# A change to a kernel

A Trainium2 kernel in raw Bass. Each change is traced through the code before it is run; then its result is given, and at the end why.

## The inputs

From the reference program:

~~~python
kernel_name = 'mk_cond_resid_d4_seqx_r8_055f47'
~~~

The reference program's inputs, by name, type and shape:

~~~text
x: float32 [8, 128, 512]
itok_B_2_6: int32 [8]
itok_B_1_7: int32 [8]
itok_B_0_23: int32 [8]
itok_Bx16_0_63: int32 [8, 16]
itok_B_207_1644: int32 [8]
L0_cond_W_gate: float32 [1376, 512]
L0_cond_W_up: float32 [1376, 512]
L0_cond_W_down: float32 [512, 1376]
L0_cond_A_gate: float32 [1, 16, 16, 512]
L0_cond_B_gate: float32 [1, 16, 1376, 16]
L0_cond_A_up: float32 [1, 16, 16, 512]
L0_cond_B_up: float32 [1, 16, 1376, 16]
L0_cond_A_down: float32 [1, 16, 16, 1376]
L0_cond_B_down: float32 [1, 16, 512, 16]
L1_cond_weight: float32 [512, 512]
L1_cond_bias: float32 [512]
L1_cond_lora_a_weights: float32 [8, 16, 512]
L1_cond_lora_b_weights: float32 [8, 512, 16]
L1_cond_scaling_factors: float32 [8]
L2_cond_W: float32 [512, 512]
L2_cond_b: float32 [512]
L2_cond_lora_As: float32 [32, 512, 16]
L2_cond_lora_Bs: float32 [32, 16, 512]
L3_cond_Wq: float32 [4096, 512]
L3_cond_Wk: float32 [1024, 512]
L3_cond_Wv: float32 [1024, 512]
L3_cond_Wo: float32 [512, 4096]
L3_cond_q_norm_w: float32 [128]
L3_cond_k_norm_w: float32 [128]
L3_cond_k_cache: float32 [64, 32, 8, 128]
L3_cond_v_cache: float32 [64, 32, 8, 128]
~~~

## The kernel

This version passes the check below. Parts that the changes do not touch are left out, as marked.

~~~python
from contextlib import ExitStack
import numpy as np
import concourse.bass as bass
from concourse import mybir
F32 = mybir.dt.float32
I32 = mybir.dt.int32
ALU = mybir.AluOpType
ACT = mybir.ActivationFunctionType
AX = mybir.AxisListType
P = 128
B, S, H = 8, 128, 512
KT = H // P
R = 16
F = 1376
FT = -(-F // P)
# ... lines 16 to 19 left out
BLK = 4
NBLK = B // BLK
TB = BLK * S
D, HQ, HK = 128, 32, 8
REP = HQ // HK
PAGES, PSIZE, NPP = 64, 32, 16
L = NPP * PSIZE
LT = L // P
NK = L + S
JT = NK // P
G = 2
NPAIR = HK // G
HP = G * REP
NH = HP + G
SCALE0, SCALE2 = 0.5, 2.0
SCALE = 1.0 / float(np.sqrt(D))
# ... lines 36 to 41 stand in the diff
        self.sem, self.base, self.n = sem, base, 0
    def inc(self, ins):
        self.n += 1
        return ins.then_inc(self.sem, 1)
    def value(self, back=0):
        return self.base + (self.n - back)
def build_program(nc, a):
    x, out = a["x"], a["out"]
    x_scratch = nc.dram_tensor("x3_transposed", [B, P, KT * S], F32).ap()
    ctx = ExitStack()
    with ctx:
        def sem(name):
            return ctx.enter_context(nc.semaphore(name))
        def tensor(scope, name, shape, dt=F32):
            return scope.enter_context(nc.sbuf_tensor(name, shape, dt))
        bank = [ctx.enter_context(nc.psum_tensor(f"bank{i}", [P, 512], F32)) for i in range(2)]
        wide = [ctx.enter_context(nc.psum_tensor(f"wide{i}", [P, 1024], F32)) for i in range(2)]
        tail = [ctx.enter_context(nc.psum_tensor(f"tail{i}", [P, 512], F32)) for i in range(2)]
        ident = tensor(ctx, "ident", [P, P])
        lane = tensor(ctx, "lane", [P, 1], I32)
        lane_f = tensor(ctx, "lane_f", [P, 1])
# ... lines 63 to 70 left out
        seqlens = tensor(ctx, "seqlens", [P, B], I32)
# ... lines 72 to 78 left out
        row_d = tensor(ctx, "row_d", [P, B], I32)
        row_o = tensor(ctx, "row_o", [P, B], I32)
        row_i = tensor(ctx, "row_i", [P, B, KT], I32)
# ... lines 82 to 87 stand in the diff
        s_rows = sem("rows_ready")
        s_scale = sem("scale_gathered")
# ... lines 90 to 157 left out
        for raw_t, wait, dst in ((w1_raw, s_w1, w1T), (w2_raw, s_w2, w2T)):
# ... lines 159 to 173 left out
        with nc.Block() as block:
# ... lines 175 to 255 left out
            def _(dve):
                step = Count(s_dve)
                def then(ins):
                    step.inc(ins)
                    dve.wait_ge(s_dve, step.value())
# ... lines 261 to 288 left out
                v.tensor_scalar(mask2[:, :], hot16[:, :], SCALE2, None, ALU.mult).then_inc(s_rows, 1)
# ... lines 290 to 305 left out
        s_xs = sem("xT_stored")
        s_gu = sem("gate_up_full")
        s_si = sem("silu_ready")
        s_act = sem("act_ready")
        s_yf = sem("layer_out_full")
        s_x1 = sem("x_updated")
        s_res = sem("bias_added")
        m_full = [sem(f"xpose_full{i}") for i in range(2)]
        m_free = [sem(f"xpose_free{i}") for i in range(2)]
        NXT = 4
        NA, NB_ = 2 * NXT, 2 * NXT + 5
        NY = 3 * BLK
# ... lines 318 to 321 left out
        with nc.Block() as block:
            @block.sync
            def _(sp):
# ... lines 325 to 346 stand in the diff
                with pe.Fori(0, NBLK) as t:
# ... lines 348 to 354 stand in the diff
                            for i in range(BLK):
                                last = nc.tensor.transpose(bank[k % 2][:, i * S:(i + 1) * S], xb[:, i, k * P:(k + 1) * P], ident[:, :])
                            full[k % 2].inc(last)
                        begin(0)
                        begin(1)
                    def lora_rows(aT, rhs, rows):
                        begin(1)
                        for k, n in enumerate(rows):
# ... lines 363 to 369 stand in the diff
                        y.inc(nc.tensor.matmul(yb[:, :], lora[:, i * S:(i + 1) * S], loraB[:, :], start=False, stop=True))
                    pe.wait_ge(s_x, t * 16 + 16)
                    transpose_x()
                    lora_rows(lambda k, n: agT[:, k, :], xT, [P] * KT)
# ... lines 374 to 398 stand in the diff
                with act.Fori(0, NBLK) as t:
                    full = Count(m_full[0], t * NA)
                    def copy_x():
                        for k in range(0, KT, 2):
# ... lines 403 to 413 stand in the diff
            @block.vector
            def _(dve):
                v = nc.vector
                with dve.Fori(0, NBLK) as t:
                    full = Count(m_full[1], t * NB_)
                    y = Count(s_yf, t * NY)
                    def arrive():
                        full.n += 1
                        dve.wait_ge(m_full[1], full.value())
                    def copy_x():
                        for k in range(1, KT, 2):
                            arrive()
                            v.tensor_copy(xT[:, k, :], bank[1][:, :]).then_inc(m_free[1], 1)
                    def mask_rows(dst, mask):
                        arrive()
                        v.tensor_tensor(dst[:, :].rearrange("p (b c) -> p b c", b=BLK), bank[1][:, :].rearrange("p (b c) -> p b c", b=BLK),
                                        mask[:, bass.ds(t * BLK, BLK)].rearrange("p (b o) -> p b o", o=1).to_broadcast([P, BLK, S]),
                                        ALU.mult).then_inc(m_free[1], 1)
                    def update(i, base):
# ... lines 433 to 439 stand in the diff
                    for j, n in enumerate(FROWS):
                        dve.wait_ge(s_si, t * FT + j + 1)
                        v.tensor_tensor(actT[0:n, j, :], silu[0:n, j % 2, :], up_bank(j)[0:n, :], ALU.mult).then_inc(s_act, 1)
# ... lines 443 to 445 left out
                    for n, mask in enumerate((mask1, mask2)):
                        copy_x()
                        mask_rows(tg, mask)
                        dve.wait_ge(s_res, t * 2 + n + 1)
# ... lines 450 to 457 stand in the diff
    wo_raw = tensor(ctx, "wo_raw", [P, KT, QW])
    wqT = tensor(ctx, "wqT", [P, KT, QW])
    wkvT = tensor(ctx, "wkvT", [P, KT, 2 * G * D])
    woT = tensor(ctx, "woT", [P, HP, H])
    xTb = tensor(ctx, "xTb", [P, KT, S])
    k_raw = tensor(ctx, "k_raw", [P, LT, G * D])
    vt = tensor(ctx, "vt", [P, JT, G * D])
    rows_now = tensor(ctx, "rows_now", [P, LT], I32)
    qk = tensor(ctx, "qk", [P, NH, D])
    ra = tensor(ctx, "ra", [P, NH, D])
    rb = tensor(ctx, "rb", [P, NH, D])
    qT = tensor(ctx, "qT", [P, G, REP * S])
    kT = tensor(ctx, "kT", [P, G, NK])
    sm = tensor(ctx, "sm", [P, 2, NK])
    pr = tensor(ctx, "pr", [P, HP, NK])
    prT = tensor(ctx, "prT", [P, G, JT, REP * S])
    oT = tensor(ctx, "oT", [P, G, REP * S])
    rope = tensor(ctx, "rope", [P, B, 2, 2, D])
    trig = prT[:, 0, 0:4, :].rearrange("p c (b d) -> p c b d", b=B)
    normw = tensor(ctx, "normw", [P, 2, D])
    freq = tensor(ctx, "freq", [P, D // 2])
    pos = tensor(ctx, "pos", [P, B])
    seq_f = tensor(ctx, "seq_f", [P, B])
    key_no = tensor(ctx, "key_no", [P, NK])
    bias = tensor(ctx, "bias", [P, NK])
    ss = tensor(ctx, "ss", [P, NH])
    var = tensor(ctx, "var", [P, NH])
    rs = tensor(ctx, "rs", [P, NH])
    nt = tensor(ctx, "nt", [P, NH])
    mx = tensor(ctx, "mx", [P, HP])
    nm = tensor(ctx, "nm", [P, HP])
    den = tensor(ctx, "den", [P, HP])
    rden = tensor(ctx, "rden", [P, HP])
    tick = tensor(ctx, "tick", [P, 3])
    s_in = sem("norm_weights_loaded")
    s_w = sem("pair_weights_loaded")
    s_xt = sem("xTb_loaded")
    s_k = sem("cached_keys_loaded")
    s_v = sem("cached_values_loaded")
    s_rowsnow = sem("rows_now_ready")
    s_rowskv = sem("pair_rows_ready")
    s_carry = sem("pool_waits_carried")
    s_keyno = sem("key_numbers_made")
    s_trig = sem("angles_ready")
    s_sincos = sem("sines_ready")
    s_step = sem("dve_step3")
    s_kc = sem("new_keys_copied")
    s_sq = sem("squares_ready")
    s_rope = sem("rotated")
    s_sfull = sem("scores_full")
    s_sfree = sem("scores_masked")
    s_nm = sem("negative_max_ready")
    s_exp = sem("exp_done")
    s_rden = sem("denominator_ready")
    s_p = sem("probs_ready")
    s_pv = sem("values_summed")
    s_o = sem("values_copied")
# ... lines 515 to 526 stand in the diff
        for t in range(2 * G):
            yield [wkv_raw[:, t, k * P:(k + 1) * P] for k in range(KT)], wkvT[:, :, t * P:(t + 1) * P]
        for h in range(HP):
            yield [wo_raw[:, t, h * D:(h + 1) * D] for t in range(KT)], woT[:, h, :].rearrange("p (t c) -> p t c", t=KT)
    k_rows = a["L3_cond_k_cache"].rearrange("a s (e g) d -> (a s e) (g d)", g=G)
# ... lines 532 to 550 stand in the diff
            nc.gpsimd.memset(tick[:, 1:3], 0.0).then_inc(s_keyno, 1)
# ... lines 552 to 561 stand in the diff
                nc.gpsimd.dma_start(wkv_raw[:, G:2 * G, :], a["L3_cond_Wv"][bass.ds(pair * (G * D), G * D)].rearrange("(t p) h -> p t h", p=P)).then_inc(s_w, 16)
# ... lines 563 to 581 stand in the diff
                                                     bass.IndirectOffsetOnAxis(ap=rows_now[:, t:t + 1], axis=0)).then_inc(s_v, 16)
# ... lines 583 to 662 stand in the diff
            act.wait_ge(s_trig, 1)
# ... lines 664 to 724 stand in the diff
            step = Count(s_step)
            def then(ins):
                step.inc(ins)
                dve.wait_ge(s_step, step.value())
# ... lines 729 to 735 stand in the diff
            c1 = np.float32(6.28125)
            c2 = np.float32(np.floor((TWO_PI - float(c1)) * 2.0 ** 21) / 2.0 ** 21)
# ... lines 738 to 751 stand in the diff
            for i in range(2):
                w1 = normw[:, i:i + 1, 0:half].to_broadcast([P, B, half])
# ... lines 754 to 757 left out
                last = v.tensor_tensor(rope[:, :, i, 1, half:D], sin, w1, ALU.mult)
            then(last)
# ... lines 760 to 844 stand in the diff
          "L0_cond_W_gate", "L0_cond_W_up", "L0_cond_W_down", "L0_cond_A_gate", "L0_cond_B_gate", "L0_cond_A_up",
# ... lines 846 to 860 left out
~~~

## The check

Each version is built for the chip and then run in the instruction-level simulator with its race detector on. The run must end, and the outputs must be finite and agree with the reference within bounds. A version can fail by a data race, a semaphore race, a deadlock, NaN or inf, wrong values, a read of memory that it has not written, or a refusal by the build. The simulator fills memory that was never written with NaN and refuses most reads of bytes that still belong to an earlier tile.

## Change 1, to the kernel above

~~~diff
--- before.py
+++ after.py
@@ -36,6 +36,7 @@
 THETA, EPS = 10000.0, 1e-6
 NEG = -1e30
 TWO_PI = 2.0 * np.pi
+FIRST = 1
 ROUND = 1.5 * 2.0 ** 23
 class Count:
     def __init__(self, sem, base=0):
@@ -82,6 +83,7 @@
         row_kv = tensor(ctx, "row_kv", [P, B * LT], I32)
         kv_f = tensor(ctx, "kv_f", [P, B * LT])
         scale1 = tensor(ctx, "scale1", [P, 1])
+        prime = tensor(ctx, "prime", [P, 16])
         x_acc = tensor(ctx, "x_acc", [P, B, H])
         s_const = sem("constants_made")
         s_small = sem("small_loaded")
@@ -325,22 +327,25 @@
                 for t in range(NBLK):
                     if t:
                         sp.wait_ge(s_xa, t)
+                        sp.wait_ge(s_xs, t * (16 * BLK))
                     sp.dma_start(xb[:, :, :], x[t * BLK:(t + 1) * BLK].rearrange("b p h -> p b h")).then_inc(s_x, 16)
-                    sp.wait_ge(m_free[0], (t + 1) * NA)
-                    sp.wait_ge(m_free[1], (t + 1) * NB_)
+                    sp.wait_ge(m_free[0], (t + 1) * NA + FIRST)
+                    sp.wait_ge(m_free[1], (t + 1) * NB_ + FIRST)
                     for i in range(BLK):
                         sp.dma_start(x_scratch[t * BLK + i].rearrange("p (k c) -> p k c", k=KT),
                                      xT[:, :, i * S:(i + 1) * S]).then_inc(s_xs, 16)
                 sp.wait_ge(s_xs, 16 * B)
             @block.gpsimd
             def _(pool):
+                for i, primed in enumerate((m_free[0], m_free[1], s_act, s_x1)):
+                    nc.gpsimd.memset(prime[:, i:i + 1], 0.0).then_inc(primed, FIRST)
                 with pool.Fori(0, NBLK) as t:
                     for n, bias in enumerate((bias1, bias2)):
-                        pool.wait_ge(s_x1, t * NY + BLK * (n + 1))
+                        pool.wait_ge(s_x1, t * NY + BLK * (n + 1) + FIRST)
                         for i in range(BLK):
                             last = nc.gpsimd.tensor_tensor(xres[:, i, :], xb[:, i, :], bias[:, :], ALU.add)
                         last.then_inc(s_res, 1)
-                    pool.wait_ge(s_x1, t * NY + NY)
+                    pool.wait_ge(s_x1, t * NY + NY + FIRST)
                     nc.gpsimd.tensor_copy(x_acc[:, bass.ds(t * BLK, BLK), :], xb[:, :, :]).then_inc(s_xa, 1)
             @block.tensor
             def _(pe):
@@ -348,7 +353,7 @@
                     full = [Count(m_full[0], t * NA), Count(m_full[1], t * NB_)]
                     y = Count(s_yf, t * NY)
                     def begin(i):
-                        pe.wait_ge(m_free[i], full[i].value())
+                        pe.wait_ge(m_free[i], full[i].value() + FIRST)
                     def transpose_x():
                         for k in range(KT):
                             begin(k % 2)
@@ -363,7 +368,7 @@
                             last = nc.tensor.matmul(bank[1][:, :], aT(k, n), rhs[0:n, k, :], start=(k == 0), stop=(k == len(rows) - 1))
                         full[1].inc(last)
                     def layer_out(i, lhs, rhs, rows, lora, loraB):
-                        pe.wait_ge(s_x1, y.value(1) if y.n else y.value())
+                        pe.wait_ge(s_x1, (y.value(1) if y.n else y.value()) + FIRST)
                         yb = tail[y.n % 2]
                         for k, n in enumerate(rows):
                             nc.tensor.matmul(yb[:, :], lhs[0:n, k, i * S:(i + 1) * S], rhs[0:n, k, :], start=(k == 0), stop=False)
@@ -374,25 +379,25 @@
                     lora_rows(lambda k, n: auT[:, k, :], xT, [P] * KT)
                     begin(1)
                     for j, n in enumerate(FROWS):
-                        pe.wait_ge(s_act, t * FT + max(j - 1, 0))
+                        pe.wait_ge(s_act, t * FT + max(j - 1, 0) + FIRST)
                         for w, tl, bT, dst in ((wgT, tg, bgT, gate_bank(j)), (wuT, tu, buT, up_bank(j))):
                             for k in range(KT):
                                 nc.tensor.matmul(dst[0:n, :], w[:, k, j * P:j * P + n], xT[:, k, :], start=(k == 0), stop=False)
                             last = nc.tensor.matmul(dst[0:n, :], bT[:, j * P:j * P + n], tl[:, :], start=False, stop=True)
                         last.then_inc(s_gu, 1)
-                    pe.wait_ge(s_act, t * FT + FT)
+                    pe.wait_ge(s_act, t * FT + FT + FIRST)
                     lora_rows(lambda k, n: adT[0:n, k, :], actT, FROWS)
                     begin(1)
                     for i in range(BLK):
                         layer_out(i, actT, wdT, FROWS, td, bdT)
                     for n, (aT, w, bT) in enumerate(((a1T, w1T, b1T), (a2T, w2T, b2T))):
-                        pe.wait_ge(s_x1, y.value())
+                        pe.wait_ge(s_x1, y.value() + FIRST)
                         transpose_x()
                         lora_rows(lambda k, m: aT[:, k].rearrange("p b r -> p (b r)") if aT is a2T else aT[:, k, :], xT, [P] * KT)
                         begin(1)
                         for i in range(BLK):
                             layer_out(i, xT, w, [P] * KT, tg, bT)
-                    pe.wait_ge(s_x1, y.value())
+                    pe.wait_ge(s_x1, y.value() + FIRST)
                     transpose_x()
             @block.scalar
             def _(act):
@@ -403,11 +408,10 @@
                             full.n += 1
                             act.wait_ge(m_full[0], full.value())
                             nc.scalar.copy(xT[:, k, :], bank[0][:, :]).then_inc(m_free[0], 1)
-                    act.wait_ge(s_xs, t * (16 * BLK))
                     copy_x()
                     for j, n in enumerate(FROWS):
                         act.wait_ge(s_gu, t * FT + j + 1)
-                        act.wait_ge(s_act, t * FT + max(j - 1, 0))
+                        act.wait_ge(s_act, t * FT + max(j - 1, 0) + FIRST)
                         nc.scalar.activation(silu[0:n, j % 2, :], gate_bank(j)[0:n, :], ACT.Silu).then_inc(s_si, 1)
                     for _ in range(NXT - 1):
                         copy_x()
@@ -433,7 +437,6 @@
                         y.n += 1
                         dve.wait_ge(s_yf, y.value())
                         v.tensor_tensor(xb[:, i, :], tail[(y.n - 1) % 2][:, :], base[:, i, :], ALU.add).then_inc(s_x1, 1)
-                    dve.wait_ge(s_xs, t * (16 * BLK))
                     copy_x()
                     mask_rows(tg, mask0)
                     mask_rows(tu, mask0)
@@ -450,8 +453,8 @@
                         for i in range(BLK):
                             update(i, xres)
                     copy_x()
-        build_attention(nc, a, ctx, tensor, sem, bank, wide, tail, ident, lane_f, seqlens, row_kv, x_acc, x_scratch, out)
-def build_attention(nc, a, ctx, tensor, sem, bank, wide, tail, ident, lane_f, seqlens, row_kv, x_acc, x_scratch, out):
+        build_attention(nc, a, ctx, tensor, sem, bank, wide, tail, ident, lane_f, seqlens, row_kv, prime, x_acc, x_scratch, out)
+def build_attention(nc, a, ctx, tensor, sem, bank, wide, tail, ident, lane_f, seqlens, row_kv, prime, x_acc, x_scratch, out):
     QW = HP * D
     wq_raw = tensor(ctx, "wq_raw", [P, HP, H])
     wkv_raw = tensor(ctx, "wkv_raw", [P, 2 * G, H])
@@ -515,12 +518,13 @@
     s_y = sem("out_share_full")
     s_yadd = sem("out_share_added")
     s_out = sem("out_stored")
+    t_full = [sem(f"probs_transposed{i}") for i in range(2)]
+    t_free = [sem(f"probs_copied{i}") for i in range(2)]
     c_full = [sem(f"chunk_full{i}") for i in range(2)]
     c_free = [sem(f"chunk_free{i}") for i in range(2)]
-    WCH = HP + 2 * G + HP
-    UCH = 8 + G * JT
-    assert WCH % 2 == 0 and UCH % 2 == 0
-    WC, UC = WCH // 2, UCH // 2
+    WC = (HP + 2 * G + HP) // 2
+    FRONT, BACK = (5, 4), (1, 1)
+    PAIRC = [WC + B * (FRONT[i] + BACK[i]) for i in range(2)]
     def weight_jobs():
         for t in range(HP):
             yield [wq_raw[:, t, k * P:(k + 1) * P] for k in range(KT)], wqT[:, :, t * P:(t + 1) * P]
@@ -532,19 +536,29 @@
     v_rows = a["L3_cond_v_cache"].rearrange("a s (e g) d -> (a s e) (g d)", g=G)
     def unit(pair, b):
         return pair * B + b
-    def chunk_base(pair, b):
-        return pair * (WC + B * UC) + b * UC + WC
+    def uses(i, pair, b):
+        if isinstance(b, int) and b == 0:
+            return pair * PAIRC[i] + WC
+        return pair * PAIRC[i] + (b - 1) * (FRONT[i] + BACK[i]) + (WC + FRONT[i])
+    def turns(eng, pair, turn):
+        turn(pair, 0, True, False)
+        with eng.Fori(0, B - 1) as last:
+            turn(pair, last + 1, True, True)
+        turn(pair, B, False, True)
     with nc.Block() as block:
         @block.sync
         def _(sp):
             sp.dma_start(normw[:, 0, :], a["L3_cond_q_norm_w"].rearrange("(o d) -> o d", o=1).to_broadcast([P, D])).then_inc(s_in, 16)
             sp.dma_start(normw[:, 1, :], a["L3_cond_k_norm_w"].rearrange("(o d) -> o d", o=1).to_broadcast([P, D])).then_inc(s_in, 16)
             sp.dma_start(freq[:, :], a["inv_freq"].rearrange("(o d) -> o d", o=1).to_broadcast([P, D // 2])).then_inc(s_in, 16)
-            sp.wait_ge(s_yadd, NPAIR * B)
+            sp.wait_ge(s_yadd, NPAIR * B + FIRST)
             sp.dma_start(out.rearrange("b p h -> p b h"), x_acc[:, :, :]).then_inc(s_out, 16)
             sp.wait_ge(s_out, 16)
         @block.gpsimd
         def _(pool):
+            for i, primed in enumerate((s_rowskv, s_sq, s_sfull, s_pv, s_carry, c_free[0], c_free[1], t_free[0], t_free[1],
+                                        s_sfree, s_o, s_yadd, s_rope, s_p)):
+                nc.gpsimd.memset(prime[:, i:i + 1], 0.0).then_inc(primed, FIRST)
             nc.gpsimd.iota(key_no[:, 0:L], [[1, L]], base=0, channel_multiplier=0,
                            allow_small_or_imprecise_dtypes=True).then_inc(s_keyno, 1)
             nc.gpsimd.memset(key_no[:, L:NK], -1.0).then_inc(s_keyno, 1)
@@ -552,10 +566,10 @@
             pool.wait_ge(s_keyno, 3)
             NCARRY = 1 + 3 * B
             def carry(n):
-                pool.wait_ge(s_carry, n)
+                pool.wait_ge(s_carry, n + FIRST)
                 nc.gpsimd.tensor_tensor(tick[:, 2:3], tick[:, 1:2], tick[:, 1:2], ALU.add).then_inc(s_carry, 1)
             with pool.Fori(0, NPAIR) as pair:
-                pool.wait_ge(s_sq, pair * (B * G))
+                pool.wait_ge(s_sq, pair * (B * G) + FIRST)
                 carry(pair * NCARRY)
                 nc.gpsimd.dma_start(wq_raw[:, :, :], a["L3_cond_Wq"][bass.ds(pair * QW, QW)].rearrange("(t p) h -> p t h", p=P)).then_inc(s_w, 16)
                 nc.gpsimd.dma_start(wkv_raw[:, 0:G, :], a["L3_cond_Wk"][bass.ds(pair * (G * D), G * D)].rearrange("(t p) h -> p t h", p=P)).then_inc(s_w, 16)
@@ -563,19 +577,19 @@
                 nc.gpsimd.dma_start(wo_raw[:, :, :], a["L3_cond_Wo"][:, bass.ds(pair * QW, QW)].rearrange("(t p) e -> p t e", p=P)).then_inc(s_w, 16)
                 with pool.Fori(0, B) as b:
                     u = unit(pair, b)
-                    pool.wait_ge(s_sq, u * G)
+                    pool.wait_ge(s_sq, u * G + FIRST)
                     carry(pair * NCARRY + b * 3 + 1)
                     nc.gpsimd.dma_start(xTb[:, :, :].rearrange("p k c -> p (k c)"),
                                         x_scratch[bass.ds(b, 1)].rearrange("o p n -> (o p) n")).then_inc(s_xt, 16)
-                    pool.wait_ge(s_rowskv, pair)
+                    pool.wait_ge(s_rowskv, pair + FIRST)
                     nc.gpsimd.tensor_copy(rows_now[:, :], row_kv[:, bass.ds(b * LT, LT)]).then_inc(s_rowsnow, 1)
-                    pool.wait_ge(s_sfull, u * HP)
+                    pool.wait_ge(s_sfull, u * HP + FIRST)
                     pool.wait_ge(s_rowsnow, u + 1)
                     carry(pair * NCARRY + b * 3 + 2)
                     for t in range(LT):
                         nc.gpsimd.indirect_dma_start(k_raw[:, t, :], None, k_rows,
                                                      bass.IndirectOffsetOnAxis(ap=rows_now[:, t:t + 1], axis=0)).then_inc(s_k, 16)
-                    pool.wait_ge(s_pv, u * G)
+                    pool.wait_ge(s_pv, u * G + FIRST)
                     carry(pair * NCARRY + b * 3 + 3)
                     for t in range(LT):
                         nc.gpsimd.indirect_dma_start(vt[:, t, :], None, v_rows,
@@ -583,80 +597,106 @@
                     pool.wait_ge(s_v, (u + 1) * (16 * LT))
         @block.tensor
         def _(pe):
+            def turn(pair, b, front, back):
+                n, u = unit(pair, b), unit(pair, b - 1)
+                full = [Count(c, uses(i, pair, b)) for i, c in enumerate(c_full)]
+                def begin(i):
+                    pe.wait_ge(c_free[i], full[i].value() + FIRST)
+                def project(i, w, width):
+                    begin(i)
+                    for k in range(KT):
+                        last = nc.tensor.matmul(bank[i][:, 0:width], xTb[:, k, :], w[:, k, :], start=(k == 0), stop=(k == KT - 1))
+                    full[i].inc(last)
+                def transposes(i, pieces):
+                    begin(i)
+                    for c, piece in enumerate(pieces):
+                        last = nc.tensor.transpose(bank[i][:, c * P:(c + 1) * P], piece, ident[:, :])
+                    full[i].inc(last)
+                def probs_of(g, j):
+                    return [pr[:, g * REP + i, j * P:(j + 1) * P] for i in range(REP)]
+                def probs_wide(g, w):
+                    pe.wait_ge(s_p, u * HP + (g + 1) * REP + FIRST)
+                    pe.wait_ge(t_free[w], u * G + g + FIRST)
+                    for c, piece in enumerate(probs_of(g, 2 * w) + probs_of(g, 2 * w + 1)):
+                        last = nc.tensor.transpose(wide[w][:, c * P:(c + 1) * P], piece, ident[:, :])
+                    last.then_inc(t_full[w], 1)
+                def values(g, w):
+                    pe.wait_ge(t_free[w], u * G + g + 1 + FIRST)
+                    for j in (2 * w, 2 * w + 1):
+                        nc.tensor.matmul(tail[g][:, :], vt[:, j, g * D:(g + 1) * D], prT[:, g, j, :], start=(j == 0), stop=False)
+                def values_new(g, i):
+                    begin(i)
+                    j = JT - 1
+                    nc.tensor.matmul(tail[g][:, :], vt[:, j, g * D:(g + 1) * D], prT[:, g, j, :], start=False, stop=True).then_inc(s_pv, 1)
+                def score(h):
+                    if h < 2:
+                        pe.wait_ge(t_free[h], n * G + FIRST)
+                        pe.wait_ge(s_sfree, n * HP + FIRST)
+                    else:
+                        pe.wait_ge(s_sfree, n * HP + (h - 1) + FIRST)
+                    g, i = h // REP, h % REP
+                    q = qT[:, g, i * S:(i + 1) * S]
+                    nc.tensor.matmul(wide[h % 2][:, 0:L], q, kT[:, g, 0:L], start=True, stop=True)
+                    nc.tensor.matmul(wide[h % 2][:, L:NK], q, kT[:, g, L:NK], start=True, stop=True).then_inc(s_sfull, 1)
+                if front:
+                    begin(0)
+                    begin(1)
+                    pe.wait_ge(s_xt, n * 16 + 16)
+                    project(0, wkvT[:, :, 0:G * D], G * D)
+                    project(1, wqT[:, :, 0:REP * D], REP * D)
+                if back:
+                    pe.wait_ge(s_sfree, u * HP + HP + FIRST)
+                    probs_wide(0, 0)
+                    probs_wide(0, 1)
+                    transposes(1, probs_of(0, JT - 1))
+                if front:
+                    project(0, wqT[:, :, REP * D:QW], REP * D)
+                if back:
+                    pe.wait_ge(s_yadd, u + FIRST)
+                    pe.wait_ge(s_v, u * (16 * LT) + 16 * LT)
+                    values(0, 0)
+                    probs_wide(1, 0)
+                    values(0, 1)
+                    probs_wide(1, 1)
+                    values_new(0, 1)
+                    transposes(0, probs_of(1, JT - 1))
+                if front:
+                    pe.wait_ge(s_k, n * (16 * LT) + 16 * LT)
+                    transposes(1, [k_raw[:, t, 0:D] for t in range(LT)])
+                if back:
+                    pe.wait_ge(s_o, u * G + FIRST)
+                    values(1, 0)
+                    values(1, 1)
+                    values_new(1, 0)
+                if front:
+                    transposes(0, [k_raw[:, t, D:2 * D] for t in range(LT)])
+                    project(0, wkvT[:, :, G * D:2 * G * D], G * D)
+                if back:
+                    for h in range(HP):
+                        if h % REP == 0:
+                            pe.wait_ge(s_o, u * G + h // REP + 1 + FIRST)
+                        last = nc.tensor.matmul(tail[0][:, :], oT[:, h // REP, (h % REP) * S:(h % REP + 1) * S], woT[:, h, :],
+                                                start=(h == 0), stop=(h == HP - 1))
+                    last.then_inc(s_y, 1)
+                if front:
+                    pe.wait_ge(s_rope, n * G + 1 + FIRST)
+                    transposes(1, [ra[:, i, :] for i in range(REP)])
+                    transposes(0, [ra[:, REP + i, :] for i in range(G)])
+                    pe.wait_ge(s_rope, n * G + 2 + FIRST)
+                    transposes(1, [ra[:, REP + G + i, :] for i in range(REP)])
+                    begin(0)
+                    begin(1)
+                    for h in range(HP):
+                        score(h)
             with pe.Fori(0, NPAIR) as pair:
-                full = [Count(c, pair * (WC + B * UC)) for c in c_full]
+                full = [Count(c, pair * PAIRC[i]) for i, c in enumerate(c_full)]
                 pe.wait_ge(s_w, pair * 64 + 64)
                 for i, (pieces, _) in enumerate(weight_jobs()):
-                    pe.wait_ge(c_free[i % 2], full[i % 2].value())
+                    pe.wait_ge(c_free[i % 2], full[i % 2].value() + FIRST)
                     for c, piece in enumerate(pieces):
                         last = nc.tensor.transpose(bank[i % 2][:, c * P:(c + 1) * P], piece, ident[:, :])
                     full[i % 2].inc(last)
-                with pe.Fori(0, B) as b:
-                    u = unit(pair, b)
-                    full = [Count(c, chunk_base(pair, b)) for c in c_full]
-                    def begin(i):
-                        pe.wait_ge(c_free[i], full[i].value())
-                    def project(i, w):
-                        begin(i)
-                        for k in range(KT):
-                            last = nc.tensor.matmul(bank[i][:, :], xTb[:, k, :], w[:, k, :], start=(k == 0), stop=(k == KT - 1))
-                        full[i].inc(last)
-                        return last
-                    def transposes(i, pieces):
-                        begin(i)
-                        for c, piece in enumerate(pieces):
-                            last = nc.tensor.transpose(bank[i][:, c * P:(c + 1) * P], piece, ident[:, :])
-                        full[i].inc(last)
-                        return last
-                    def score(h):
-                        if h < 2:
-                            pe.wait_ge(s_sfree, u * HP)
-                        else:
-                            pe.wait_ge(s_sfree, u * HP + (h - 1))
-                        g, i = h // REP, h % REP
-                        q = qT[:, g, i * S:(i + 1) * S]
-                        nc.tensor.matmul(wide[h % 2][:, 0:L], q, kT[:, g, 0:L], start=True, stop=True)
-                        nc.tensor.matmul(wide[h % 2][:, L:NK], q, kT[:, g, L:NK], start=True, stop=True).then_inc(s_sfull, 1)
-                    begin(0)
-                    begin(1)
-                    pe.wait_ge(s_xt, u * 16 + 16)
-                    project(0, wkvT)
-                    project(1, wqT[:, :, 0:REP * D])
-                    project(0, wqT[:, :, REP * D:QW])
-                    pe.wait_ge(s_k, (u + 1) * (16 * LT))
-                    transposes(1, [k_raw[:, t, 0:D] for t in range(LT)])
-                    transposes(0, [k_raw[:, t, D:2 * D] for t in range(LT)])
-                    pe.wait_ge(s_rope, u * G + 1)
-                    transposes(1, [ra[:, i, :] for i in range(REP)])
-                    transposes(0, [ra[:, REP + i, :] for i in range(G)])
-                    begin(0)
-                    begin(1)
-                    for h in range(REP):
-                        score(h)
-                    pe.wait_ge(s_rope, u * G + 2)
-                    transposes(1, [ra[:, REP + G + i, :] for i in range(REP)])
-                    begin(1)
-                    for h in range(REP, HP):
-                        score(h)
-                    for g in range(G):
-                        pe.wait_ge(s_p, u * HP + (g + 1) * REP)
-                        for j in range(JT):
-                            transposes((g * JT + j) % 2, [pr[:, g * REP + i, j * P:(j + 1) * P] for i in range(REP)])
-                        begin(0)
-                        begin(1)
-                        pe.wait_ge(s_o, u * G + g)
-                        if g == 0:
-                            pe.wait_ge(s_v, (u + 1) * (16 * LT))
-                        for j in range(JT):
-                            last = nc.tensor.matmul(tail[0][:, :], vt[:, j, g * D:(g + 1) * D], prT[:, g, j, :], start=(j == 0), stop=(j == JT - 1))
-                        last.then_inc(s_pv, 1)
-                    pe.wait_ge(s_yadd, u)
-                    for h in range(HP):
-                        if h % REP == 0:
-                            pe.wait_ge(s_o, u * G + h // REP + 1)
-                        last = nc.tensor.matmul(tail[1][:, :], oT[:, h // REP, (h % REP) * S:(h % REP + 1) * S], woT[:, h, :],
-                                                start=(h == 0), stop=(h == HP - 1))
-                    last.then_inc(s_y, 1)
+                turns(pe, pair, turn)
         @block.scalar
         def _(act):
             ac = nc.scalar
@@ -664,61 +704,71 @@
             for i in range(2):
                 last = ac.activation(trig[:, 2 + i, :, :], trig[:, i, :, :], ACT.Sin)
             last.then_inc(s_sincos, 1)
+            def turn(pair, b, front, back):
+                n, u = unit(pair, b), unit(pair, b - 1)
+                full0 = Count(c_full[0], uses(0, pair, b))
+                def arrive():
+                    full0.n += 1
+                    act.wait_ge(c_full[0], full0.value())
+                def squares(h0, m):
+                    for h in range(h0, h0 + m):
+                        last = ac.activation(ra[:, h, :], qk[:, h, :], ACT.Square, accum_out=ss[:, h:h + 1])
+                    last.then_inc(s_sq, 1)
+                def copy_probs(g):
+                    act.wait_ge(t_full[0], u * G + g + 1)
+                    ac.copy(prT[:, g, 0:2, :], wide[0][:, :].rearrange("p (j c) -> p j c", j=2)).then_inc(t_free[0], 1)
+                def copy_values(g):
+                    act.wait_ge(s_pv, u * G + g + 1 + FIRST)
+                    ac.copy(oT[:, g, :], tail[g][:, :]).then_inc(s_o, 1)
+                def exponential(h):
+                    act.wait_ge(s_nm, n * HP + h + 1)
+                    if h % REP == 0:
+                        act.wait_ge(s_pv, n * G + FIRST)
+                    ac.activation(pr[:, h, :], sm[:, h % 2, :], ACT.Exp, bias=nm[:, h:h + 1], scale=SCALE,
+                                  accum_out=den[:, h:h + 1]).then_inc(s_exp, 1)
+                def normalise(h):
+                    act.wait_ge(s_rden, n * HP + h + 1)
+                    ac.activation(pr[:, h, :], pr[:, h, :], ACT.Copy, scale=rden[:, h:h + 1]).then_inc(s_p, 1)
+                if front:
+                    arrive()
+                    act.wait_ge(s_rope, n * G + FIRST)
+                    ac.copy(qk[:, REP:REP + G, :], bank[0][:, 0:G * D].rearrange("p (h d) -> p h d", d=D)).then_inc(c_free[0], 1)
+                if back:
+                    copy_probs(0)
+                if front:
+                    act.wait_ge(c_free[0], full0.value() + FIRST)
+                    act.wait_ge(c_free[1], uses(1, pair, b) + 1 + FIRST)
+                    squares(0, REP + G)
+                    arrive()
+                    ac.copy(qk[:, REP + G:NH, :], bank[0][:, :].rearrange("p (h d) -> p h d", d=D)).then_inc(c_free[0], 1)
+                    act.wait_ge(c_free[0], full0.value() + FIRST)
+                    squares(REP + G, REP)
+                if back:
+                    copy_probs(1)
+                    copy_values(0)
+                    arrive()
+                    ac.copy(prT[:, 1, JT - 1, :], bank[0][:, :]).then_inc(c_free[0], 1)
+                    copy_values(1)
+                if front:
+                    arrive()
+                    ac.copy(kT[:, 1, 0:L], bank[0][:, :]).then_inc(c_free[0], 1)
+                    arrive()
+                    ac.copy(vt[:, LT, :], bank[0][:, 0:G * D]).then_inc(c_free[0], 1)
+                    arrive()
+                    ac.copy(kT[:, :, L:NK], bank[0][:, 0:G * S].rearrange("p (g c) -> p g c", g=G)).then_inc(c_free[0], 1)
+                    for h in range(HP):
+                        exponential(h)
+                        if h:
+                            normalise(h - 1)
+                    normalise(HP - 1)
             with act.Fori(0, NPAIR) as pair:
-                full = Count(c_full[0], pair * (WC + B * UC))
+                full = Count(c_full[0], pair * PAIRC[0])
                 for i, (_, dst) in enumerate(weight_jobs()):
                     if i % 2 == 0:
                         full.n += 1
                         act.wait_ge(c_full[0], full.value())
                         ac.copy(dst, bank[0][:, :].rearrange("p (t c) -> p t c", t=KT)).then_inc(c_free[0], 1)
-                with act.Fori(0, B) as b:
-                    u = unit(pair, b)
-                    full0 = Count(c_full[0], chunk_base(pair, b))
-                    def arrive():
-                        full0.n += 1
-                        act.wait_ge(c_full[0], full0.value())
-                    def squares(h0, n):
-                        for h in range(h0, h0 + n):
-                            last = ac.activation(ra[:, h, :], qk[:, h, :], ACT.Square, accum_out=ss[:, h:h + 1])
-                        last.then_inc(s_sq, 1)
-                    arrive()
-                    act.wait_ge(s_rope, u * G)
-                    ac.copy(qk[:, REP:REP + G, :], bank[0][:, 0:G * D].rearrange("p (h d) -> p h d", d=D)).then_inc(s_kc, 1)
-                    ac.copy(vt[:, LT, :], bank[0][:, G * D:2 * G * D]).then_inc(c_free[0], 1)
-                    act.wait_ge(s_kc, u + 1)
-                    act.wait_ge(c_free[1], chunk_base(pair, b) + 1)
-                    squares(0, REP + G)
-                    arrive()
-                    ac.copy(qk[:, REP + G:NH, :], bank[0][:, :].rearrange("p (h d) -> p h d", d=D)).then_inc(c_free[0], 1)
-                    act.wait_ge(c_free[0], full0.value())
-                    squares(REP + G, REP)
-                    arrive()
-                    ac.copy(kT[:, 1, 0:L], bank[0][:, :]).then_inc(c_free[0], 1)
-                    arrive()
-                    ac.copy(kT[:, :, L:NK], bank[0][:, 0:G * S].rearrange("p (g c) -> p g c", g=G)).then_inc(c_free[0], 1)
-                    def exponential(h):
-                        act.wait_ge(s_nm, u * HP + h + 1)
-                        if h % REP == 0:
-                            act.wait_ge(s_pv, u * G)
-                        ac.activation(pr[:, h, :], sm[:, h % 2, :], ACT.Exp, bias=nm[:, h:h + 1], scale=SCALE,
-                                      accum_out=den[:, h:h + 1]).then_inc(s_exp, 1)
-                    def normalise(h):
-                        act.wait_ge(s_rden, u * HP + h + 1)
-                        ac.activation(pr[:, h, :], pr[:, h, :], ACT.Copy, scale=rden[:, h:h + 1]).then_inc(s_p, 1)
-                    def copy_probs(g):
-                        for j in range(JT):
-                            if (g * JT + j) % 2 == 0:
-                                arrive()
-                                ac.copy(prT[:, g, j, :], bank[0][:, :]).then_inc(c_free[0], 1)
-                        act.wait_ge(s_pv, u * G + g + 1)
-                        ac.copy(oT[:, g, :], tail[0][:, :]).then_inc(s_o, 1)
-                    for h in range(HP):
-                        exponential(h)
-                        if h:
-                            normalise(h - 1)
-                    normalise(HP - 1)
-                    for g in range(G):
-                        copy_probs(g)
+                turns(act, pair, turn)
         @block.vector
         def _(dve):
             v = nc.vector
@@ -729,7 +779,7 @@
             dve.wait_ge(s_in, 48)
             v.tensor_copy(seq_f[:, :], seqlens[:, :])
             then(v.tensor_scalar(pos[:, :], seqlens[:, :], lane_f[:, 0:1], None, ALU.add))
-            angle, turns = trig[:, 2, :, :], trig[:, 3, :, :]
+            angle, turned = trig[:, 2, :, :], trig[:, 3, :, :]
             for b in range(B):
                 last = v.tensor_scalar(angle[:, b, :], freq[:, :], pos[:, b:b + 1], None, ALU.mult)
             then(last)
@@ -738,14 +788,14 @@
             c3 = np.float32(TWO_PI - float(c1) - float(c2))
             for i, quarter in ((0, 0.0), (1, 0.25)):
                 red = trig[:, i, :, :]
-                then(v.tensor_scalar(turns, angle, 1.0 / TWO_PI, quarter, ALU.mult, ALU.add))
-                then(v.tensor_scalar(turns, turns, ROUND, ROUND, ALU.add, ALU.subtract))
-                then(v.scalar_tensor_tensor(red, turns, -float(c1), angle, ALU.mult, ALU.add))
-                then(v.scalar_tensor_tensor(red, turns, -float(c2), red, ALU.mult, ALU.add))
-                then(v.scalar_tensor_tensor(red, turns, -float(c3), red, ALU.mult, ALU.add))
+                then(v.tensor_scalar(turned, angle, 1.0 / TWO_PI, quarter, ALU.mult, ALU.add))
+                then(v.tensor_scalar(turned, turned, ROUND, ROUND, ALU.add, ALU.subtract))
+                then(v.scalar_tensor_tensor(red, turned, -float(c1), angle, ALU.mult, ALU.add))
+                then(v.scalar_tensor_tensor(red, turned, -float(c2), red, ALU.mult, ALU.add))
+                then(v.scalar_tensor_tensor(red, turned, -float(c3), red, ALU.mult, ALU.add))
                 then(v.tensor_scalar(red, red, quarter * TWO_PI, 3.1415925, ALU.add, ALU.min))
                 then(v.tensor_scalar(red, red, -3.1415925, None, ALU.max))
-            v.tensor_scalar(turns[:, 0, 0:1], pos[:, 0:1], 0.0, None, ALU.mult).then_inc(s_trig, 1)
+            v.tensor_scalar(turned[:, 0, 0:1], pos[:, 0:1], 0.0, None, ALU.mult).then_inc(s_trig, 1)
             dve.wait_ge(s_sincos, 1)
             half = D // 2
             sin, cos = trig[:, 2, :, :], trig[:, 3, :, :]
@@ -760,85 +810,89 @@
             dve.wait_ge(s_keyno, 2)
             first_steps = step.n
             NSTEP = 33
+            def turn(pair, b, front, back):
+                n, u = unit(pair, b), unit(pair, b - 1)
+                full1 = Count(c_full[1], uses(1, pair, b))
+                at = Count(s_step, n * NSTEP + first_steps)
+                def then(ins):
+                    at.inc(ins)
+                    dve.wait_ge(s_step, at.value())
+                def arrive():
+                    full1.n += 1
+                    dve.wait_ge(c_full[1], full1.value())
+                def rotate(part, h0, m0, kinds):
+                    dve.wait_ge(s_sq, n * G + part + 1 + FIRST)
+                    x_, y_, t_ = var[:, h0:h0 + m0], rs[:, h0:h0 + m0], nt[:, h0:h0 + m0]
+                    then(v.tensor_scalar(x_, ss[:, h0:h0 + m0], 1.0 / D, EPS, ALU.mult, ALU.add))
+                    then(v.tensor_scalar(y_.bitcast(I32), x_.bitcast(I32), -0.5, float(0x5F3759DF), ALU.mult, ALU.add))
+                    for _ in range(4):
+                        then(v.tensor_tensor(t_, y_, y_, ALU.mult))
+                        then(v.scalar_tensor_tensor(t_, t_, -0.5, x_, ALU.mult, ALU.mult))
+                        then(v.scalar_tensor_tensor(y_, t_, 1.5, y_, ALU.add, ALU.mult))
+                    for k0, m, kind in kinds:
+                        q, o, s = qk[:, k0:k0 + m, :], ra[:, k0:k0 + m, :], rb[:, k0:k0 + m, :]
+                        cos_w, sin_w = (rope[:, bass.ds(b, 1), kind, i, :] for i in range(2))
+                        v.tensor_tensor(o, q, cos_w.to_broadcast([P, m, D]), ALU.mult)
+                        v.tensor_tensor(s[:, :, 0:half], q[:, :, half:D], sin_w[:, :, 0:half].to_broadcast([P, m, half]), ALU.mult)
+                        last = v.tensor_tensor(s[:, :, half:D], q[:, :, 0:half], sin_w[:, :, half:D].to_broadcast([P, m, half]), ALU.mult)
+                    then(last)
+                    o, s = ra[:, h0:h0 + m0, :], rb[:, h0:h0 + m0, :]
+                    then(v.tensor_tensor(o, o, s, ALU.add))
+                    v.tensor_tensor(o, o, y_.rearrange("p (h o) -> p h o", o=1).to_broadcast([P, m0, D]), ALU.mult).then_inc(s_rope, 1)
+                def copy_probs(g):
+                    dve.wait_ge(t_full[1], u * G + g + 1)
+                    v.tensor_copy(prT[:, g, 2:4, :], wide[1][:, :].rearrange("p (j c) -> p j c", j=2)).then_inc(t_free[1], 1)
+                def mask_max(h):
+                    if h >= 2:
+                        dve.wait_ge(s_exp, n * HP + h - 1)
+                    dve.wait_ge(s_sfull, n * HP + h + 1 + FIRST)
+                    v.memset(tick[:, 0:1], 0.0)
+                    v.tensor_tensor_reduce(sm[:, h % 2, :], wide[h % 2][:, 0:NK], bias[:, :], 1.0, -3.0e38, ALU.add, ALU.max,
+                                           mx[:, h:h + 1]).then_inc(s_sfree, 1)
+                    dve.wait_ge(s_sfree, n * HP + h + 1 + FIRST)
+                    v.tensor_scalar(nm[:, h:h + 1], mx[:, h:h + 1], -SCALE, None, ALU.mult).then_inc(s_nm, 1)
+                def reciprocal(h):
+                    dve.wait_ge(s_exp, n * HP + h + 1)
+                    v.reciprocal(rden[:, h:h + 1], den[:, h:h + 1]).then_inc(s_rden, 1)
+                if front:
+                    then(v.tensor_scalar(bias[:, :], key_no[:, :], seq_f[:, bass.ds(b, 1)], NEG, ALU.is_ge, ALU.mult))
+                    arrive()
+                    v.tensor_copy(qk[:, 0:REP, :], bank[1][:, :].rearrange("p (h d) -> p h d", d=D)).then_inc(c_free[1], 1)
+                if back:
+                    copy_probs(0)
+                    arrive()
+                    v.tensor_copy(prT[:, 0, JT - 1, :], bank[1][:, :]).then_inc(c_free[1], 1)
+                if front:
+                    rotate(0, 0, REP + G, ((0, REP, 0), (REP, G, 1)))
+                if back:
+                    copy_probs(1)
+                if front:
+                    arrive()
+                    v.tensor_copy(kT[:, 0, 0:L], bank[1][:, :]).then_inc(c_free[1], 1)
+                    rotate(1, REP + G, REP, ((REP + G, REP, 0),))
+                if back:
+                    dve.wait_ge(s_y, u + 1)
+                    now = x_acc[:, bass.ds(b - 1, 1), :]
+                    v.tensor_tensor(now, tail[0][:, :].rearrange("p (o h) -> p o h", o=1), now, ALU.add).then_inc(s_yadd, 1)
+                if front:
+                    for g in range(G):
+                        arrive()
+                        v.tensor_copy(qT[:, g, :], bank[1][:, :]).then_inc(c_free[1], 1)
+                    dve.wait_ge(s_p, n * HP + FIRST)
+                    for h in range(HP):
+                        mask_max(h)
+                        if h:
+                            reciprocal(h - 1)
+                    reciprocal(HP - 1)
+                    assert at.n == NSTEP, at.n
             with dve.Fori(0, NPAIR) as pair:
-                full = Count(c_full[1], pair * (WC + B * UC))
+                full = Count(c_full[1], pair * PAIRC[1])
                 for i, (_, dst) in enumerate(weight_jobs()):
                     if i % 2 == 1:
                         full.n += 1
                         dve.wait_ge(c_full[1], full.value())
                         v.tensor_copy(dst, bank[1][:, :].rearrange("p (t c) -> p t c", t=KT)).then_inc(c_free[1], 1)
-                with dve.Fori(0, B) as b:
-                    u = unit(pair, b)
-                    full1 = Count(c_full[1], chunk_base(pair, b))
-                    at = Count(s_step, u * NSTEP + first_steps)
-                    def then(ins):
-                        at.inc(ins)
-                        dve.wait_ge(s_step, at.value())
-                    def arrive():
-                        full1.n += 1
-                        dve.wait_ge(c_full[1], full1.value())
-                    def rotate(part, h0, n, kinds):
-                        dve.wait_ge(s_sq, u * G + part + 1)
-                        x_, y_, t_ = var[:, h0:h0 + n], rs[:, h0:h0 + n], nt[:, h0:h0 + n]
-                        then(v.tensor_scalar(x_, ss[:, h0:h0 + n], 1.0 / D, EPS, ALU.mult, ALU.add))
-                        then(v.tensor_scalar(y_.bitcast(I32), x_.bitcast(I32), -0.5, float(0x5F3759DF), ALU.mult, ALU.add))
-                        for _ in range(4):
-                            then(v.tensor_tensor(t_, y_, y_, ALU.mult))
-                            then(v.scalar_tensor_tensor(t_, t_, -0.5, x_, ALU.mult, ALU.mult))
-                            then(v.scalar_tensor_tensor(y_, t_, 1.5, y_, ALU.add, ALU.mult))
-                        for k0, m, kind in kinds:
-                            q, o, s = qk[:, k0:k0 + m, :], ra[:, k0:k0 + m, :], rb[:, k0:k0 + m, :]
-                            cos_w, sin_w = (rope[:, bass.ds(b, 1), kind, i, :] for i in range(2))
-                            v.tensor_tensor(o, q, cos_w.to_broadcast([P, m, D]), ALU.mult)
-                            v.tensor_tensor(s[:, :, 0:half], q[:, :, half:D], sin_w[:, :, 0:half].to_broadcast([P, m, half]), ALU.mult)
-                            last = v.tensor_tensor(s[:, :, half:D], q[:, :, 0:half], sin_w[:, :, half:D].to_broadcast([P, m, half]), ALU.mult)
-                        then(last)
-                        o, s = ra[:, h0:h0 + n, :], rb[:, h0:h0 + n, :]
-                        then(v.tensor_tensor(o, o, s, ALU.add))
-                        v.tensor_tensor(o, o, y_.rearrange("p (h o) -> p h o", o=1).to_broadcast([P, n, D]), ALU.mult).then_inc(s_rope, 1)
-                    def mask_max(h):
-                        if h >= 2:
-                            dve.wait_ge(s_exp, u * HP + h - 1)
-                        dve.wait_ge(s_sfull, u * HP + h + 1)
-                        v.memset(tick[:, 0:1], 0.0)
-                        v.tensor_tensor_reduce(sm[:, h % 2, :], wide[h % 2][:, 0:NK], bias[:, :], 1.0, -3.0e38, ALU.add, ALU.max,
-                                               mx[:, h:h + 1]).then_inc(s_sfree, 1)
-                        dve.wait_ge(s_sfree, u * HP + h + 1)
-                        v.tensor_scalar(nm[:, h:h + 1], mx[:, h:h + 1], -SCALE, None, ALU.mult).then_inc(s_nm, 1)
-                    def reciprocal(h):
-                        dve.wait_ge(s_exp, u * HP + h + 1)
-                        v.reciprocal(rden[:, h:h + 1], den[:, h:h + 1]).then_inc(s_rden, 1)
-                    then(v.tensor_scalar(bias[:, :], key_no[:, :], seq_f[:, bass.ds(b, 1)], NEG, ALU.is_ge, ALU.mult))
-                    arrive()
-                    v.tensor_copy(qk[:, 0:REP, :], bank[1][:, :].rearrange("p (h d) -> p h d", d=D)).then_inc(c_free[1], 1)
-                    rotate(0, 0, REP + G, ((0, REP, 0), (REP, G, 1)))
-                    arrive()
-                    v.tensor_copy(kT[:, 0, 0:L], bank[1][:, :]).then_inc(c_free[1], 1)
-                    arrive()
-                    v.tensor_copy(qT[:, 0, :], bank[1][:, :]).then_inc(c_free[1], 1)
-                    dve.wait_ge(s_p, u * HP)
-                    mask_max(0)
-                    mask_max(1)
-                    reciprocal(0)
-                    rotate(1, REP + G, REP, ((REP + G, REP, 0),))
-                    for h in range(2, REP):
-                        mask_max(h)
-                        reciprocal(h - 1)
-                    arrive()
-                    v.tensor_copy(qT[:, 1, :], bank[1][:, :]).then_inc(c_free[1], 1)
-                    for h in range(REP, HP):
-                        mask_max(h)
-                        reciprocal(h - 1)
-                    reciprocal(HP - 1)
-                    for g in range(G):
-                        for j in range(JT):
-                            if (g * JT + j) % 2 == 1:
-                                arrive()
-                                v.tensor_copy(prT[:, g, j, :], bank[1][:, :]).then_inc(c_free[1], 1)
-                    dve.wait_ge(s_y, u + 1)
-                    now = x_acc[:, bass.ds(b, 1), :]
-                    v.tensor_tensor(now, tail[1][:, :].rearrange("p (o h) -> p o h", o=1), now, ALU.add).then_inc(s_yadd, 1)
-                    assert at.n == NSTEP, at.n
+                turns(dve, pair, turn)
                 dve.wait_ge(s_v, (pair + 1) * (B * 16 * LT))
                 v.tensor_scalar(row_kv[:, :], row_kv[:, :], 1.0, None, ALU.add).then_inc(s_rowskv, 1)
 _NAMES = ["x", "itok_B_2_6", "itok_B_1_7", "itok_B_0_23", "itok_Bx16_0_63", "itok_B_207_1644",
~~~

### Trace

1. Hunks in order.
 - Constants: `FIRST = 1`; new SBUF tensor `prime` [P,16].
 - First block: the pool primes `m_free[0]`, `m_free[1]`, `s_act`, `s_x1`; waits on these gain `FIRST`. The `s_xs` waits leave ACT and DVE, and SP gains one before the `xb` load.
 - Attention set-up: `t_full`/`t_free`, `FRONT`/`BACK`, `PAIRC`, `uses`, `turns`; 14 semaphores primed; pool waits shifted by one.
 - PE: each turn holds the front of unit n and the back of unit n-1. The V projection becomes a separate, later use of bank 0. Probabilities go through `wide`, values through `tail[g]`, the output share through `tail[0]`.
 - ACT and DVE: matching turns; `turns` the angle becomes `turned`; `x_acc` is indexed by b-1.

2. Primes. Is a first wait satisfiable by the wrong increment? `begin(0)` at t=0 waits `m_free[0]` >= 1. ACT adds to it only after `m_full[0]`, which PE raises after that wait, so the prime must come first. `s_act` and `s_x1` follow the same chain through `s_gu` and `s_yf`. The memsets write columns 0 to 3, then 0 to 13 of 16, each fp32 and on GpSimd into SBUF, which is legal.

3. `s_o` in attention: at turn 1 PE waits `u * G + FIRST` = 1, and ACT may already have added through `copy_values(0)`. But ACT had first waited on `s_rope` >= 1 and PE on `s_sfree` >= 1. Of the 14 primes, `s_rope` is thirteenth and `s_o` eleventh on the same pool queue. The threshold asks only for earlier units' copies, and for unit 0 there are none, so no stale data can follow from this wait.

4. Removed `s_xs` waits. At t=1 ACT rewrites `xT` after `m_full[0]`; PE raises that after `s_x` >= 32; SP issues that load after `sp.wait_ge(s_xs, 64)`, which is 4 stores of 16. The four reads of `xT` have ended. Closed by the new SP wait, for DVE as well.

5. Bank counts. Bank 0 front: K, Q second half, `k_raw` second group, V, rotated keys = 5; back: last probabilities of g=1 = 1. Bank 1 front: Q first half, `k_raw` first group, two query transposes = 4; back 1. `WC` = (8+4+8)/2 = 10. `PAIRC` = 10+8*6 = 58 and 10+8*5 = 50. `uses(0, 0, 1)` = 15, `uses(0, 0, 8)` = 42+15 = 57, plus the final back = 58. The counts agree.

6. `wide`. `probs_wide` writes 8 pieces of 128 = 1024 columns, each piece inside one bank. It follows `s_sfree` >= u*8+8+1, so all masks have read. `score(0)` and `score(1)` wait `t_free[h]` >= n*G+1, all copies of earlier units. From h=2 the wait n*8+(h-1)+1 covers mask h-2. These close.

7. `tail`. `values(0, 0)` follows `s_yadd` >= u+1, so the previous output share was added. `values(1, 0)` follows `s_o` >= 2u+1, so the earlier copy of `tail[1]` is done. The output share restarts `tail[0]` after `s_o` >= 2u+2. `start` at j=0 and `stop` at j=4 are alone in their banks. Closed.

8. Can the turn order hang? Turn 1: PE does K and Q1, then the wide transposes; ACT copies K, then `copy_probs(0)`; DVE copies Q1, then `copy_probs(0)`, then the bank 1 piece. PE then does Q2, and ACT squares. `values(0, 0)` needs `s_v` >= 64, which the pool obtained for unit 0 after the prime of `s_pv`. The output of `probs_wide(1, 1)` is copied by DVE after `rotate(0, ...)`, whose `s_sq` increment comes from ACT before Q2 is needed. No cycle appears. At turn 8 `s_v` for unit 7 needs `s_pv` >= 15, raised in turn 7.

9. `vt[:, LT, :]` is rewritten by ACT after the V projection's `c_full[0]`. That matmul follows `values_new(1, 0)` on PE, and the Trainium skill's TensorE page states that matmuls complete in program order. The old values have been read.

10. `xTb`: who frees it? The removed code used `project(0, wkvT)`, giving K and V in one product before any squares. Now V is `project(0, wkvT[:, :, G * D:2 * G * D], G * D)`, placed after `transposes(0, [k_raw[:, t, D:2 * D] ...])`, and it reads all of `xTb`. The pool's load for unit n waits `s_sq` >= n*G+1.

11. Pair 0, unit 0. ACT raises `s_sq` to 2 after `squares(0, REP + G)` and to 3 after `squares(REP + G, REP)`. Only then does ACT reach `arrive()` and `ac.copy(kT[:, 1, 0:L], ...)`, which frees bank 0 for the V projection: its `begin(0)` needs WC+3+1 = 14, including that copy. So the V reads always start after `s_sq` = 3.

12. Pool meanwhile. For b=0 it passes `s_sfull` >= 1 and `s_pv` >= 1 on primes, loads keys and values, and waits `s_v` >= 64. At b=1 it waits `s_sq` >= 1*2+1 = 3, runs `carry(4)`, which depends on the pool only, and issues the DMA into `xTb`. Is there another wait tying this to the V matmuls? The `s_sfull` wait of b=1 stands after the DMA. `s_rowskv`, `s_rowsnow`, `s_k` and `s_v` say nothing about V. None exists.

13. Middle trip, n=3. The pool passes `s_pv` >= 7, which PE raises at `values_new(1, 0)` of turn 3, still before V. It loads values, then waits `s_sq` >= 9 for b=4, already met by turn 3's squares, and issues the load. Again nothing covers V of unit 3. The value load's latency makes an overlap less likely but gives no order. At the pair boundary unit 8's load waits `s_sq` >= 17, with the same gap against V of unit 7.

14. Remaining places. `x_acc` uses b-1 = 0..7; `rope` uses b = 0..7 in fronts only. `qk`, `ra` and `pr` keep their `s_rope` and `s_pv` guards. `kT` is rewritten after scores that precede on PE. NSTEP stays 33: 1 + 14+2 + 14+2. `prime` adds only 64 bytes per partition.

15. Weighing. Counts, bank reuse and primes hold. The one fault is the late V projection reading `xTb` while the next unit's DMA may write it, released by `s_sq` = 3 that is raised before V on every schedule. The race detector is expected to report this write-after-read from unit 0; wrong V rows would be the consequence, but the unordered access comes first.

Verdict before the run: it fails with a data race (chance of passing: 5 in 100).

### Result

The version failed with a data race.

~~~text
RaceCondition: Single-core race (core 0)
READ(xTb) without proper synchronization with prior op WRITE(xTb) that updates xTb_loaded to 32, but this READ only waited on xTb_loaded >= 16. The prior op is SDMA packets on SWDGE queue 0 (qPoolDynamic) engines 0,1,2,3,4,5,6,7,8,9,10,11,12,13,14,15 (#83 on engine 0).
Prior Instruction I-1744 :  PL DMACopy out=[dt.float32@xTb_set:[[512, 128], [1, 512]], R64[Pool_bcreg0_lo:Pool_bcreg0_hi]] in=[dt.float32@x3_transposed_set:R[Pool_tmp_1742][[512, 128], [1, 512]], R64[Pool_bcreg0_lo:Pool_bcreg0_hi]] queue=qPoolDynamic mode=Copy oob_is_err=True cce_op=AluOpType.bypass single_packet=False ant_dge_precooked=False  update:S[xTb_loaded]+=16
Current Instruction I-2011 :  PE Matmult wait:S[chunk_free0]>=R[PE_tmp_2008] out=[dt.float32@bank0_set:[[512, 128], [1, 256]]] in=[dt.float32@wkvT_set+256:[[2048, 128], [1, 256]], dt.float32@xTb_set:[[512, 128], [1, 128]]] start_tensor_calc=True stop_tensor_calc=False tile_size=(128, 128) tile_position=(0, 0) 
~~~

## Trying a fix

Steps 10 to 12 found it: I-2011 at `wkvT_set+256` is the V matmul reading `xTb`; I-1744 is unit 1's load, raising `xTb_loaded` to 32 past the counted 16. The load needs a wait covering V; `s_sfull`, raised later on PE, supplies it.

~~~diff
--- before.py
+++ after.py
@@ -578,5 +578,5 @@
                 with pool.Fori(0, B) as b:
                     u = unit(pair, b)
-                    pool.wait_ge(s_sq, u * G + FIRST)
+                    pool.wait_ge(s_sfull, u * HP + FIRST)
                     carry(pair * NCARRY + b * 3 + 1)
                     nc.gpsimd.dma_start(xTb[:, :, :].rearrange("p k c -> p (k c)"),
~~~

At `u * HP + FIRST` every score of the earlier units has completed, and PE issues them after V, K and Q, so all reads of `xTb` precede the load. Unit 0 passes on the prime. A hang would need those scores to wait for the load they release; they need only their own unit's inputs, and the earlier unit's values are already loaded in time. The bank counts stay. A different hidden race is the remaining risk. Chance of passing: 87 in 100.

The patched version passed the check.

The pass confirms that raising the load's wait to `s_sfull` removes the race; the patched version was not run on a chip. It is a cure, with more order than V needs: all eight scores of the earlier unit must end first, so the `xTb` load no longer overlaps them. The second `pool.wait_ge(s_sfull, u * HP + FIRST)`, before the key loads, now repeats the same threshold on the same queue and adds no order.

## Why change 1 failed

The rule: the reload of a buffer must be ordered after the last read of its old contents, here by a wait on a semaphore that is raised after that read. Before the change `s_sq` was such a semaphore, because `project(0, wkvT)` made K and V in one product, and the second `squares` came after the copy of Q's second half, the last projection.

A chip could give wrong values too: engines synchronize only through semaphores, so V could use the next unit's `xTb` (not run).

The trace in hindsight. Steps 10 to 12 decided it. Recounted and correct: `PAIRC` 58 and 50, `uses` 15 and 57, bank 0 threshold 14, `s_pv` >= 7 and 15, `s_sq` 9 and 17, NSTEP 33.

Step 15 is false in "expected to report this write-after-read": the message reports a READ against a prior WRITE, since the load came first in the run. The unordered pair is the same.

The result settles that the checker reaches the overlap for unit 0. The patched version's pass supports the closures on banks, `tail`, `wide` and turn order in the simulator only. No second fault showed.

To carry over. When a read is moved later, as here by splitting a projection, recheck every buffer it reads: whatever lets the next write into the buffer start must be ordered after the new last read, not only after the old one.
